# A change to a kernel

A Trainium2 kernel in raw Bass. Each change is traced through the code before it is run; then its result is given, and at the end why.

## The inputs

From the reference program:

~~~python
kernel_name = 'mk_macaron_d1_jaxref_r8_c6a4de'
~~~

The reference program's inputs, by name, type and shape:

~~~text
L0_attn_x: float32 [8, 1024, 128]
L0_attn_Wq: float32 [128, 128]
L0_attn_Wk: float32 [128, 128]
L0_attn_Wv: float32 [128, 128]
L0_attn_Wo: float32 [128, 128]
L0_attn_bo: float32 [128]
L0_ffn_Wg: float32 [8, 128, 512]
L0_ffn_Wu: float32 [8, 128, 512]
L0_ffn_Wd: float32 [8, 512, 128]
~~~

## The kernel

This version passes the check below. Parts that the changes do not touch are left out, as marked.

~~~python
from collections import defaultdict
from contextlib import ExitStack
import concourse.bass as bass
from concourse import mybir
P = 128
F32 = mybir.dt.float32
F16 = mybir.dt.float16
BF16 = mybir.dt.bfloat16
I32 = mybir.dt.int32
ALU = mybir.AluOpType
ACT = mybir.ActivationFunctionType
AX = mybir.AxisListType
LN_EPS = 1e-5
ATT_EPS = 1e-5
HEADS = 16
W_EXP = 4
MIN_EXP = 40
H_EXP = 2 * (7 + W_EXP + 1) - 15
SQUARE_EXP = 20
F_EXP = 14
D_EXP = 8
F_H_EXP = 2 * (F_EXP + 4) - 15
EXP_MASK = 0x7F800000
LAG = 4
ATT_STEP = 102
NORM_LEAD = 15
OWED = {-3: 1, -2: 2, -1: 3, 0: 4, 1: 1, 2: -1, 3: -1, 4: -1, 5: -1}
QUIET = range(-4, 1)
TURNED = 8
SPARE = 680
ROWS_FROM = 20
def macaron_program(nc, x_d, wq_d, wk_d, wv_d, wo_d, bo_d, wg_d, wu_d, wd_d, out_d):
    B, L, E = x_d.shape
    X, _, FF = wg_d.shape
    D = E // HEADS
    T = 512
    TT = T // P
    BB = L // T
    NB = B * BB
    SL = FF // P
    NC = X * SL
    NP = 4
    CUTS = (0, SL, 2 * SL, 4 * SL, NC)
    NZ = len(CUTS) - 1
    assert E == P and BB == 2 and FF % P == 0 and L % T == 0 and X % NP == 0
    MAXIMA = [(1, "root_power", 3), (2, "root_unscale", 3), (2, "root_scale", 3), (3, "group_scales", 1), (3, "w_max", (0, 2)), (2, "w_max", (2, 1)), (7, "w_scale", 4), (8, "w_max", (1, 2)), (9, "w_max", (2, 2)),
              (11, "w_scale", 5), (16, "w_max", (0, 3)),
              (17, "w_max", (0, 4)), (18, "w_max", (1, 3)), (20, "w_max", (1, 4)), (21, "w_max", (2, 3)),
              (22, "w_max", (2, 4)), (22, "w_rows", 6), (25, "w_scale", 6), (40, "h_scales", 0)]
    WARM = (9, 1, 1)
    SPREADS = [(3, 3), (5, 4), (11, 5), (25, 6)]
    LATE = {("g", 1): 3, ("u", 1): 4, ("d", 1): 9, ("g", 2): 12, ("u", 2): 13, ("g", 3): 15, ("u", 3): 16, ("d", 2): 17}
    VECTOR_LOW = {(w, x): SL * x + (16 if x >= 4 else 8) + v for w, v in (("g", -5), ("u", -4), ("d", 1)) for x in range(4 - (w == "d"), X)}
    VECTOR_LOW.update({("g", 2): 13, ("u", 2): 14, ("d", 2): 19, ("g", 1): 4, ("u", 1): 5})
    order = [(1, 0), (1, 1), (1, 2), (1, 3), (2, 0), (1, 4), (2, 1), (1, 5), (2, 2), (1, 6), (1, 7)]
    order += [(2, b) for b in range(3, B)]
    segs = [(f, b * BB + j) for f, b in order for j in range(BB)]
    seg_of = {fb: s for s, fb in enumerate(segs)}
    NS = len(segs)
    NU = NS * NC
    parts = [(s, CUTS[z], CUTS[z + 1]) for z in range(NZ) for s in range(2)] + [(s, 0, NC) for s in range(2, NS - 1)]
    parts += [(NS - 1, 0, ROWS_FROM), (NS - 1, ROWS_FROM, NC)]
    units = [(s, c) for s, c0, c1 in parts for c in range(c0, c1)]
    starts, ends_at, u = [], [], 0
    for s, c0, c1 in parts:
        starts.append(u)
        u += c1 - c0
        ends_at.append(u)
    seg_end = {s: u for (s, _, _), u in zip(parts, ends_at)}
    NE = len(parts)
    R0 = 2 * NZ - 2
    NF, N_ALL = seg_end[0], seg_end[1]
    assert B == 8 and len(seg_of) == 2 * NB
    pe_at, act_at, dve_at, pool_at, sp_at = (defaultdict(list) for _ in range(5))
    load, pair, held = defaultdict(int), {}, {}
    def room(t, n):
        share = {t: min(n, SPARE - load[t])}
        if share[t] < min(n, 192):
            return None
        while sum(share.values()) < n:
            t += 1
            share[t] = min(n - sum(share.values()), SPARE)
            if load[t] + share[t] > SPARE:
                return None
        return share
# ... lines 86 to 98 left out
    def gpsimd(t, kind, i, units):
        while any(t + k in pair for k in range(units)):
            t += 1
        pair.update({t + k: "pool" for k in range(units)})
        pool_at[t].append((kind, i))
        return t + units
    def take(t, kind, i, then=None):
        while t in held or t + 1 in held or (then and room(t + 1, T + 64) is None):
            t += 1
        held[t] = held[t + 1] = (kind, i)
        pe_at[t].append((kind, i))
        if then:
            vector(t + 1, then, i, T + 64)
        return t
    normed = {"": 0, "att_": 0}
    def layer_norm(t, i, of):
        t = vector(t, of + "stats", i, SPARE)
        t = vector(t, of + "aggr", i, SPARE // 2)
        pool_at[t].append((of + "rstd", i))
        t = max(t + 2, normed[of])
        for j in range(TT):
            act_at[t + j].append((of + "norm", TT * i + j))
        act_at[t + TT].append((of + "hi", i))
        t = gpsimd(t + TT + 1, of + "lo", i, 1)
        sp_at[t].append((of + "T", i))
        normed[of] = t
        return t + 1
    evacs = []
    def results(t, e):
        evacs.append((t - 1, "down", e))
        t = vector(t, "turn", e, T + 64)
        sp_at[t].append(("turn_out", e))
        pool_at[t + 3].append(("resid", e))
        return t + 6
    load.update({t: -(T + 64) for t in range(NF)})
    def first_use(x):
        return units.index((0, SL * x))
# ... lines 136 to 153 left out
    def blocks_of(b):
        return range(b * BB, (b + 1) * BB)
# ... lines 156 to 212 left out
        for half in range(2):
# ... lines 214 to 216 left out
        for half in range(2):
# ... lines 218 to 262 left out
    FIRST, LAST = -1, NU + LAG + 8
# ... lines 264 to 269 left out
    down_in, made = defaultdict(list), 0
# ... lines 271 to 282 left out
    with ExitStack() as ctx:
        def sb(name, shape, dt=F32):
            return ctx.enter_context(nc.sbuf_tensor(name, shape, dt))
        wg_hi, wg_lo = sb("wg_hi", [P, NC * P], F16), sb("wg_lo", [P, NC * P], F16)
        wu_hi, wu_lo = sb("wu_hi", [P, NC * P], F16), sb("wu_lo", [P, NC * P], F16)
        wd_hi, wd_lo = sb("wd_hi", [P, NC * P], F16), sb("wd_lo", [P, NC * P], F16)
        x_tok = sb("x_tok", [P, NB * TT, E])
        n_raw = NC * P
        NR = 3
# ... lines 292 to 294 left out
        raw_g, raw_u, raw_d = (arena[:, i * n_raw:(i + 1) * n_raw] for i in range(3))
# ... lines 296 to 303 left out
        def ring(name, i):
            return part[name][:, i % NR * L:(i % NR + 1) * L]
        NHF = 4
        def h_sb(n):
            return arena[:, 3 * n_raw + n % NHF * T:3 * n_raw + (n % NHF + 1) * T]
        silu_sb = sb("silu_sb", [P, 3, T])
        NH = 8
# ... lines 311 to 313 left out
        NX = 2
        xn, xa = sb("xn", [P, NX, 2, T], F16), sb("xa", [P, BB, 2, T], F16)
        xn_hi, xn_lo, xa_hi, xa_lo = xn[:, :, 0, :], xn[:, :, 1, :], xa[:, :, 0, :], xa[:, :, 1, :]
        xn_tok = sb("xn_tok", [P, 2, T])
        half_tok = sb("half_tok", [P, 4, 2, T], F16)
        stats = sb("stats", [P, 4, TT, 6])
# ... lines 320 to 323 left out
        ident, ones = sb("ident", [P, P]), sb("ones", [P, P])
# ... lines 325 to 332 left out
        def col(i):
            return scal[:, i:i + 1]
        def cells(j, k, m=1):
            return scal[:, 16 * j + k:16 * j + k + m]
        amax_row, amax_all, pow2, scale, unscale = ([cells(j, k) for k in range(16)] for j in range(5))
        G, U, DN, Q, K, V, O = (0, 3, 6, 9), (1, 4, 7, 10), (2, 5, 8, 11), 12, 13, 14, 15
        def zone(x):
            return sum(SL * x >= cut for cut in CUTS[1:-1])
# ... lines 341 to 343 left out
        def group(n):
            return sum(units[n][1] >= cut for cut in CUTS[1:-1])
        raw_of = (raw_g, raw_u, raw_d)
        PIECES = [(0, 1), (1, 2), (2, 4), (4, 6), (6, 8)]
        def piece(w, i):
            a, b = PIECES[i]
            return raw_of[w][:, a * FF:b * FF]
        psum = [ctx.enter_context(nc.psum_tensor(f"bank{i}", [P, T], F32)) for i in range(8)]
        NG, NUP = 3, 3
        gate_ps, up_ps, down_ps, misc_ps = psum[0:3], psum[3:6], psum[6], psum[7]
        rep_d = nc.dram_tensor("rep_scratch", (B, 2, P, L), F32, kind="Internal").ap()
        term_d = nc.dram_tensor("term_scratch", (B, D, P, P), F32, kind="Internal").ap()
        turn_d = nc.dram_tensor("turn_scratch", (NE + NB, T, E), F32, kind="Internal").ap()
        rden_d = nc.dram_tensor("rden_scratch", (B, HEADS, L), F32, kind="Internal").ap()
        sems = {}
        def sem(name):
            if name not in sems:
                sems[name] = ctx.enter_context(nc.semaphore(name))
            return sems[name]
        x_rows = x_d.rearrange("b l e -> (b l) e")
        out_rows = out_d.rearrange("b l e -> (b l) e")
        def block_rows(rows, blk):
            return rows[blk * T:(blk + 1) * T, :].rearrange("(t p) e -> p t e", p=P)
        def x_block(blk):
            return x_tok[:, blk * TT:(blk + 1) * TT, :]
        def x_flat(blk):
            return x_block(blk).rearrange("p t e -> p (t e)")
        def cols(j, n=T):
            return slice(j * n, (j + 1) * n)
        def by_vector(w, x):
            return x == 0 or (w, x) in VECTOR_LOW
        def low_of(w, x):
            return sem(f"w{w}_lo" if by_vector(w, x) else f"w{w}_lo_pool")
        def low_count(w, x):
            return sum(by_vector(w, y) == by_vector(w, x) for y in range(x + 1))
        SPREAD = [(0, 1), (1, 1), (2, 1), (3, 2), (5, 1), (6, 3), (9, 3)]
        NROOT = 4
        def scaled_by(w, z):
            return "gud".index(w) + 1 if z == 0 else z + 3 + (w == "d" or z > 1)
        def top_half(j):
            return amax_row[j].bitcast(BF16)[:, 1:2].to_broadcast([P, P])
        def added(r):
            return 16 * (r // D * (D - 1) + r % D)
        block = ctx.enter_context(nc.Block())
        @block.sync
        def _(sp):
            def load_x(blk):
                sp.dma_start(x_block(blk), block_rows(x_rows, blk)).then_inc(sem(f"x_in{blk}"), 16)
            def turn_out(kind, i, to):
                sp.wait_ge(sem("turn"), evac[kind, i])
                for k in range(P // Q32):
                    sp.dma_start(turn_d[to, :, cols(k, Q32)].rearrange("(s p) n -> p s n", p=Q32),
                                 turn_sb[cols(k, Q32), :].rearrange("p (s n) -> p s n", n=Q32)
                                 ).then_inc(sem("turn_out"), 16)
            load_x(0)
            def load_w(w, i):
                pair = slice(*PIECES[i])
                if w < 2:
                    sp.dma_start(piece(w, i).rearrange("p (x f) -> p x f", f=FF),
                                 (wg_d, wu_d)[w][pair, :, :].rearrange("x e f -> e x f")).then_inc(sem(f"w{w}_in{i}"), 16)
                else:
                    sp.dma_start(piece(w, i).rearrange("p (c e) -> p c e", e=E),
                                 wd_d[pair, :, :].rearrange("x (j p) e -> p (x j) e", p=P)).then_inc(sem(f"w{w}_in{i}"), 16)
# ... lines 407 to 491 left out
        def _(pe):
            def take_turn(kind, i):
                before = turn[kind, i] - 1
                if before >= 0:
                    was, k = turns[before]
                    pe.wait_ge(sem(consumer[was]), k + 1)
            def spread(i):
                k, m = SPREAD[i]
                if i < NROOT:
                    pe.wait_ge(sem("w_square"), k + m)
                elif i < NROOT + 2:
                    pe.wait_ge(sem("w_max"), 3 * (i - NROOT) + 1)
                else:
                    pe.wait_ge(sem("w_row"), 1)
                if i >= NROOT:
                    take_turn("spread", i)
                elif i:
                    pe.wait_ge(sem("root_power"), i)
                for j in range(m):
                    if i < NROOT:
                        made = pe.matmul(misc_ps[:, k + j:k + j + 1], ones_half[:, :], amax_row[k + j].bitcast(BF16)[:, 1:2], start=True, stop=True)
                        continue
                    made = pe.matmul(misc_ps[:, cols(j, P)], top_half(k + j), ident_half[:, :], start=True, stop=True)
                made.then_inc(sem("spread"), 1)
            def norm_T(s):
                if s:
                    pe.wait_ge(sem("lo_first"), 1)
                    pe.wait_ge(sem("norm_late"), 6)
                for t in range(TT):
                    if s == 0:
                        pe.wait_ge(sem(("norm", "norm_late")[t // 2]), t % 2 + 1)
                    made = pe.transpose(down_ps[:, cols(t, P)], xn_tok[:, 0, cols(t, P)], ident[:, :])
                made.then_inc(sem("norm_T"), 1)
            def firsts():
                pe.wait_ge(sem("xn_hi"), 1)
                for n in range(NG):
                    if n == 0:
                        pe.wait_ge(sem("wg_first"), 1)
                    elif n == NG - 1:
                        pe.wait_ge(sem("wg_hi"), 1)
                    pe.matmul(gate_ps[n][:, :], wg_hi[:, cols(n, P)], xn_hi[:, 0, :], start=True, stop=False)
                spread(1)
                pe.wait_ge(sem("wg_lo"), 1)
                for n in range(NG):
                    pe.matmul(gate_ps[n][:, :], wg_lo[:, cols(n, P)], xn_hi[:, 0, :], start=False, stop=False)
                spread(2)
                pe.wait_ge(sem("lo_first"), 1)
                for n in range(NG):
                    pe.matmul(gate_ps[n][:, :], wg_hi[:, cols(n, P)], xn_lo[:, 0, :], start=False, stop=True).then_inc(sem("gate"), 1)
                for n in range(NG):
                    if n == 0:
                        pe.wait_ge(sem("wu_first"), 1)
                    elif n == NG - 1:
                        pe.wait_ge(sem("wu_hi"), 1)
                    pe.matmul(up_ps[n][:, :], wu_hi[:, cols(n, P)], xn_hi[:, 0, :], start=True, stop=False)
                    pe.matmul(up_ps[n][:, :], wu_hi[:, cols(n, P)], xn_lo[:, 0, :], start=False, stop=False)
                norm_T(1)
                pe.wait_ge(sem("wu_lo"), 1)
                for n in range(NG):
                    pe.matmul(up_ps[n][:, :], wu_lo[:, cols(n, P)], xn_hi[:, 0, :], start=False, stop=True).then_inc(sem("up"), 1)
            def gate_high(n):
                s, c = units[n]
                i, bank = s % NX, gate_ps[n % NG]
                if c == 0:
                    pe.wait_ge(sem("lo_first"), 2) if s == 1 else pe.wait_ge(sem(f"xn_T{i}"), 16 * (s // NX))
                if s == 0 and c % SL == 0:
                    pe.wait_ge(sem("wg_hi"), c // SL + 1)
                if n >= NG:
                    pe.wait_ge(sem("silu"), n - NG + 1)
                pe.matmul(bank[:, :], wg_hi[:, cols(c, P)], xn_hi[:, i, :], start=True, stop=False)
                pe.matmul(bank[:, :], wg_hi[:, cols(c, P)], xn_lo[:, i, :], start=False, stop=False)
            def gate_low(n):
                s, c = units[n]
                if s == 0 and c % SL == 0:
                    pe.wait_ge(low_of("g", c // SL), low_count("g", c // SL))
                pe.matmul(gate_ps[n % NG][:, :], wg_lo[:, cols(c, P)], xn_hi[:, s % NX, :], start=False, stop=True
                          ).then_inc(sem("gate"), 1)
            def up(n):
                s, c = units[n]
                i, bank = s % NX, up_ps[n % NUP]
                if s == 0 and c % SL == 0:
                    pe.wait_ge(sem("wu_hi"), c // SL + 1)
                if n >= NF + NUP:
                    pe.wait_ge(sem("h_lo"), n - NUP - NF + 1)
                elif n >= NUP:
                    pe.wait_ge(sem("h"), n - NUP + 1)
                pe.matmul(bank[:, :], wu_hi[:, cols(c, P)], xn_hi[:, i, :], start=True, stop=False)
                pe.matmul(bank[:, :], wu_hi[:, cols(c, P)], xn_lo[:, i, :], start=False, stop=False)
                if s == 0 and c % SL == 0:
                    pe.wait_ge(low_of("u", c // SL), low_count("u", c // SL))
                pe.matmul(bank[:, :], wu_lo[:, cols(c, P)], xn_hi[:, i, :], start=False, stop=True).then_inc(sem("up"), 1)
            def down(n):
                s, c = units[n]
                i = n % NH
                pe.wait_ge(sem("h_lo"), n - NF + 1) if n >= NF else pe.wait_ge(sem("h_lo_first"), n + 1)
                if s == 0 and c % SL == 0:
                    pe.wait_ge(sem("wd_hi"), c // SL + 1)
                if n == 0:
                    pe.wait_ge(sem("lo_first"), 2)
                if n and n in starts:
                    k = starts.index(n)
                    pe.wait_ge(sem("down_add"), k) if k <= 2 * NZ else pe.wait_ge(sem("down_evac"), k - 2 * NZ)
                first, last = n in starts, n + 1 in ends_at
                if n >= starts[-1]:
# ... lines 596 to 606 left out
                if s == 0 and c % SL == 0:
                    pe.wait_ge(low_of("d", c // SL), low_count("d", c // SL))
                pe.matmul(down_ps[:, :], wd_lo[:, cols(c, P)], h_hi[:, i, :], start=False, stop=last
                          ).then_inc(sem("down"), 1)
            def down_rows(n, half):
                c, i = units[n][1], n % NH
                first, last = n in starts, n + 1 in ends_at
                for t in (2 * half, 2 * half + 1):
                    out = (misc_ps, down_ps)[half][:, cols(t, P)]
                    pe.matmul(out, h_hi[:, i, cols(t, P)], wd_hi[:, cols(c, P)],
                              start=first and t % 2 == 0, stop=False)
                    pe.matmul(out, h_lo[:, i, cols(t, P)], wd_hi[:, cols(c, P)], start=False, stop=False)
                    made = pe.matmul(out, h_hi[:, i, cols(t, P)], wd_lo[:, cols(c, P)], start=False, stop=last and t % 2 == 1)
                return made
            def project(w, j):
                pe.matmul(misc_ps[:, :], watt_hi[w], xa_hi[:, j, :], start=True, stop=False)
                pe.matmul(misc_ps[:, :], watt_hi[w], xa_lo[:, j, :], start=False, stop=False)
                return pe.matmul(misc_ps[:, :], watt_lo[w], xa_hi[:, j, :], start=False, stop=True)
            def idle(k):
                for _ in range(k):
                    pe.matmul(gate_ps[0][:, 0:P], ones[:, :], ones[:, :], start=True, stop=True)
            pe.wait_ge(sem("pool_half"), 1)
            idle(WARM[0])
            pe.wait_ge(sem("pool_const"), 1)
            spread(0)
            idle(WARM[1])
            norm_T(0)
            idle(WARM[2])
            firsts()
            for n in range(FIRST, LAST):
                if NG <= n < NU:
                    gate_high(n)
                    gate_low(n)
                if NG <= n < NU:
                    up(n)
                for kind, i in pe_at[n]:
                    if kind == "spread":
                        spread(i)
                for i in down_in[n]:
                    down(i)
                for kind, i in pe_at[n]:
                    if kind == "norm_T":
                        norm_T(i)
                    elif kind == "proj_k":
                        pe.wait_ge(sem(f"xa_T{i % BB}"), 16 * (i // BB + 1))
                        pe.wait_ge(sem("watt_turned"), 16)
                        take_turn(kind, i)
                        project(1, i % BB).then_inc(sem("proj_k"), 1)
                    elif kind == "proj_q":
                        take_turn(kind, i)
                        project(0, i % BB).then_inc(sem("proj_q"), 1)
                    elif kind == "proj_v":
                        take_turn(kind, i)
                        project(2, i % BB).then_inc(sem("proj_v"), 1)
                    elif kind == "wo":
                        pe.wait_ge(sem("out_lo"), i // BB + 1)
                        take_turn(kind, i)
                        j = cols(i % BB)
# ... lines 665 to 675 left out
        def _(act):
            def norm(blk, t, k, out, of=0):
                act.activation(xn_tok[:, of, cols(t, P)], x_tok[:, blk * TT + t, :], ACT.Identity,
                               bias=shift[:, k, t:t + 1], scale=rstd[:, k, t:t + 1]).then_inc(sem(out), 1)
            def weight_high(w, hi, raw, of, x):
                z = zone(x)
                act.wait_ge(sem("w_scale"), scaled_by(w, z))
                act.activation(hi[:, cols(x, FF)], raw[:, cols(x, FF)], ACT.Copy, scale=scale[of[z]]
                               ).then_inc(sem(f"w{w}_hi"), 1)
                if not by_vector(w, x):
                    act.activation(raw[:, cols(x, FF)], raw[:, cols(x, FF)], ACT.Copy, scale=scale[of[z]]
                                   ).then_inc(sem(f"w{w}_scaled"), 1)
            def square(j):
                x, w = divmod(j, 3)
                act.wait_ge(sem(f"w{w}_in{x}"), 16)
                if j:
                    act.wait_ge(sem("w_square"), j)
                act.activation(down_sb[:, :], raw_of[w][:, cols(x, FF)], ACT.Square, scale=2.0 ** -SQUARE_EXP,
                               accum_out=amax_row[j]).then_inc(sem("w_square"), 1)
            def silu(n):
                act.wait_ge(sem("gate"), n + 1)
                if n >= 3:
                    act.wait_ge(sem("h"), n - 2)
                act.activation(silu_sb[:, n % 3, :], gate_ps[n % NG][:, :], ACT.Silu, scale=unscale[G[group(n)]]
                               ).then_inc(sem("silu"), 1)
            def high(n):
                act.wait_ge(sem("h"), n + 1)
                if n >= NH:
                    act.wait_ge(sem("down"), n - NH + 1)
                act.activation(h_hi[:, n % NH, :], up_ps[n % NUP][:, :] if n >= NF else h_sb(n), ACT.Copy).then_inc(sem("h_hi"), 1)
            def down_evac(e):
                act.wait_ge(sem("down"), ends_at[e])
                act.wait_ge(sem("turn"), evac["down", e] - 1)
                act.wait_ge(sem("out_scale"), NZ + 1)
                act.activation(down_sb[:, :], down_ps[:, :], ACT.Copy, scale=out_scale[NZ]).then_inc(sem("down_evac"), 1)
            act.wait_ge(sem("pool_half"), 1)
            act.activation(warm[:, :], minus_half[:, :], ACT.Silu)
            square(G[0])
            act.wait_ge(sem("shift"), 1)
            for t in range(2):
                norm(0, t, 0, "norm")
            act.wait_ge(sem("w_scale"), 1)
            j = cols(1, FF // 2)
            act.activation(wg_hi[:, j], raw_g[:, j], ACT.Copy, scale=scale[G[0]]).then_inc(sem("wg_hi"), 1)
            act.wait_ge(sem("norm_T"), 1)
            act.activation(xn_hi[:, 0, :], down_ps[:, :], ACT.Copy).then_inc(sem("xn_hi"), 1)
            square(U[0])
            square(DN[0])
            act.wait_ge(sem("w_scale"), 2)
            for half, made in ((0, "wu_first"), (1, "wu_hi")):
                j = cols(half, FF // 2)
                act.activation(wu_hi[:, j], raw_u[:, j], ACT.Copy, scale=scale[U[0]]).then_inc(sem(made), 1)
            weight_high("d", wd_hi, raw_d, DN, 0)
            silu(0)
            silu(1)
            square(G[1])
            act.wait_ge(sem("norm_T"), 2)
            act.activation(xn_hi[:, 1, :], down_ps[:, :], ACT.Copy).then_inc(sem("xn_hi"), 1)
            square(U[1])
            silu(2)
            for n in range(FIRST, LAST):
                if n - LAG in ends_at[2 * NZ:-1]:
                    down_evac(ends_at.index(n - LAG))
                if 3 <= n < NU:
                    silu(n)
                if 0 <= n - 1 < NU:
                    high(n - 1)
                for kind, i in act_at[n]:
                    if kind == "wg_hi":
                        weight_high("g", wg_hi, raw_g, G, i)
                    elif kind == "wu_hi":
                        weight_high("u", wu_hi, raw_u, U, i)
                    elif kind == "wd_hi":
                        weight_high("d", wd_hi, raw_d, DN, i)
                    elif kind == "norm":
                        k, t = divmod(i, TT)
                        if t == 0:
                            act.wait_ge(sem("shift"), k)
                            act.wait_ge(sem("lo"), k - 2) if k > 2 else act.wait_ge(sem("norm_T"), k)
                        norm(segs[k][1], t, k % 2, "norm")
                    elif kind == "hi":
                        act.wait_ge(sem("norm"), TT * (i - 1) + 2)
                        if i >= 4:
                            act.wait_ge(sem(f"xn_T{i % NX}"), 16 * ((i - 2) // NX))
                        act.activation(half_tok[:, i % 2, 0, :], xn_tok[:, 0, :], ACT.Copy).then_inc(sem("hi"), 1)
                    elif kind == "att_norm":
                        a, t = divmod(i, TT)
# ... lines 763 to 767 left out
                    elif kind == "att_hi":
                        act.wait_ge(sem("att_norm"), TT * (i + 1))
                        if i >= BB:
                            act.wait_ge(sem(f"xa_T{i % BB}"), 16 * (i // BB))
                        act.activation(half_tok[:, 2 + i % 2, 0, :], xn_tok[:, 1, :], ACT.Copy).then_inc(sem("att_hi"), 1)
                    elif kind == "k_evac":
                        b, j = divmod(i, BB)
# ... lines 775 to 779 left out
                        act.activation(ka[:, cols(j)], misc_ps[:, :], ACT.Copy, scale=unscale[K])
                        act.activation(kl[:, cols(j)], misc_ps[:, :], ACT.Relu, scale=unscale[K]).then_inc(sem("k_evac"), 1)
                    elif kind == "q_evac":
                        b, j = divmod(i, BB)
# ... lines 784 to 787 left out
                        act.activation(qa[:, cols(j)], misc_ps[:, :], ACT.Copy, scale=unscale[Q])
                        act.activation(ql[:, cols(j)], misc_ps[:, :], ACT.Relu, scale=unscale[Q]).then_inc(sem("q_evac"), 1)
                    elif kind == "v_evac":
                        b, j = divmod(i, BB)
                        act.wait_ge(sem("proj_v"), i + 1)
                        if b > 1:
                            act.wait_ge(sem("k_v"), BB * D * (b - 1))
                        act.activation(v_T[:, cols(b % 2 * BB + j)], misc_ps[:, :], ACT.Copy).then_inc(sem("v_evac"), 1)
                    elif kind == "out_hi":
                        act.wait_ge(sem("att_out"), BB * (i // BB + 1))
                        j = cols(i % BB)
                        act.activation(out_hi[:, j], num[:, j], ACT.Copy).then_inc(sem("out_hi"), 1)
                    elif kind == "wo_evac":
                        act.wait_ge(sem("wo"), i + 1)
# ... lines 802 to 820 left out
        def _(dve):
            def norm_stats(blk, k, out):
                for t in range(TT):
                    made = dve.bn_stats(stats[:, k, t, :], x_tok[:, blk * TT + t, :])
                made.then_inc(sem(out), 1)
            def norm_aggr(k, done, value, out):
                dve.wait_ge(sem(done), value)
                for t in range(TT):
                    made = dve.bn_aggr(mean_var[:, k, t, :], stats[:, k, t, :])
                made.then_inc(sem(out), 1)
            def piece_max(w, i, to):
                dve.wait_ge(sem(f"w{w}_in{i}"), 16)
                dve.tensor_reduce(to, piece(w, i), AX.X, ALU.max, apply_absolute_value=True).then_inc(sem("w_max"), 1)
            def norm_eps(blk, part, value):
                dve.wait_ge(sem("mean_lead"), value)
                dve.tensor_scalar(var_eps[:, blk, part], mean_var[:, blk, part, 1], LN_EPS, None, ALU.add).then_inc(sem("eps_lead"), 1)
            def norm_shift():
                dve.wait_ge(sem("rstd_lead"), 1)
                dve.scalar_tensor_tensor(shift[:, 0, 0:2], mean_var[:, 0, 0:2, 0], -1.0, rstd[:, 0, 0:2],
                                         ALU.mult, ALU.mult).then_inc(sem("shift"), 1)
            def norm_late(blk, t):
                dve.wait_ge(sem("rstd_lead"), 2 * blk + t // 2 + 1)
                if blk:
                    dve.wait_ge(sem("norm_T"), 1)
                dve.tensor_scalar(xn_tok[:, 0, cols(t, P)], x_tok[:, blk * TT + t, :], mean_var[:, blk, t, 0:1],
                                  rstd[:, blk, t:t + 1], ALU.subtract, ALU.mult).then_inc(sem("norm_late"), 1)
            def lead_stats(blk, t):
                return dve.bn_stats(stats[:, blk, t, :], x_tok[:, blk * TT + t, :])
            def lead_aggr(blk, t):
                return dve.bn_aggr(mean_var[:, blk, t, :], stats[:, blk, t, :])
            def row_maxima(i):
                k, m = SPREAD[i]
                dve.wait_ge(sem("w_max"), 10)
                dve.tensor_reduce(cells(0, k, m), amax_part[:, :, :], AX.X, ALU.max).then_inc(sem("w_row"), 1)
            def root_power(i):
                k, m = SPREAD[i]
                dve.wait_ge(sem("spread"), i + 1)
                for j in range(m):
                    made = dve.tensor_scalar(pow2[k + j].bitcast(I32), misc_ps[:, k + j:k + j + 1].bitcast(I32), 24, 23,
                                             ALU.logical_shift_right, ALU.logical_shift_left)
                made.then_inc(sem("root_power"), 1)
            def root_unscale(i):
                k, m = SPREAD[i]
                dve.wait_ge(sem("root_power"), i + 1)
                for j in range(k, k + m):
                    made = dve.tensor_scalar(unscale[j], pow2[j], 2.0 ** -124, 2.0 ** (64 + SQUARE_EXP - F_EXP), ALU.max, ALU.mult)
                made.then_inc(sem("root_unscale"), 1)
            def root_scale(i):
                k, m = SPREAD[i]
                dve.wait_ge(sem("root_unscale"), i + 1)
                dve.reciprocal(cells(3, k, m), cells(4, k, m)).then_inc(sem("w_scale"), 1)
            def take_scale(k, m, out):
                made = dve.tensor_reduce(cells(1, k, m), misc_ps[:, 0:m * P].rearrange("p (m q) -> p m q", q=P), AX.X, ALU.max)
                made.then_inc(sem("scale_step"), 1)
                chain["scale"] += 1
                dve.wait_ge(sem("scale_step"), chain["scale"])
                for j in range(k, k + m):
                    made = dve.tensor_scalar(pow2[j].bitcast(I32), amax_all[j].bitcast(I32), EXP_MASK, None, ALU.bitwise_and)
                made.then_inc(sem("scale_step"), 1)
                chain["scale"] += 1
                dve.wait_ge(sem("scale_step"), chain["scale"])
                for j in range(k, k + m):
                    made = dve.tensor_scalar(unscale[j], pow2[j], 2.0 ** -MIN_EXP, 2.0 ** -(D_EXP if j == DN[1] else W_EXP), ALU.max, ALU.mult)
                made.then_inc(sem("scale_step"), 1)
                chain["scale"] += 1
                dve.wait_ge(sem("scale_step"), chain["scale"])
                dve.reciprocal(cells(3, k, m), cells(4, k, m)).then_inc(sem(out), 1)
            def weight_scale(i):
                dve.wait_ge(sem("spread"), i + 1)
                take_scale(*SPREAD[i], "w_scale")
            def group_scales(z):
                dve.wait_ge(sem("w_scale"), scaled_by("u", z))
                exp = F_H_EXP if z < 2 else H_EXP
                dve.tensor_scalar(h_first[z], scale[G[z]], 2.0 ** -exp, None, ALU.mult)
                dve.tensor_scalar(gu_unscale[z], unscale[G[z]], unscale[U[z]], 0.5 * 2.0 ** exp, ALU.mult, ALU.mult
                                  ).then_inc(sem("h_first"), 1)
            def group_out(z):
                dve.wait_ge(sem("w_scale"), scaled_by("d", z))
                dve.wait_ge(sem("h_first"), z + 1)
                dve.tensor_scalar(out_scale[z], gu_unscale[z], unscale[DN[z]], None, ALU.mult).then_inc(sem("out_scale"), 1)
            def weight_low(w, hi, lo, raw, of, x):
                dve.wait_ge(sem(f"w{w}_hi"), x + 1)
                dve.scalar_tensor_tensor(lo[:, cols(x, FF)], raw[:, cols(x, FF)], scale[of[zone(x)]], hi[:, cols(x, FF)],
                                         ALU.mult, ALU.subtract).then_inc(low_of(w, x), 1)
            def h(n):
                dve.wait_ge(sem("silu"), n + 1)
                dve.wait_ge(sem("up"), n + 1)
                if n in starts[0:2 * NZ:2]:
                    dve.wait_ge(sem("h_first"), group(n) + 1)
                elif n == N_ALL:
                    dve.wait_ge(sem("h_scales"), 1)
                if NHF <= n < NF:
                    dve.wait_ge(sem("h_lo_first"), n - NHF + 1)
                dve.scalar_tensor_tensor(up_ps[n % NUP][:, :] if n >= NF else h_sb(n), silu_sb[:, n % 3, :],
                                         (h_scale if n >= N_ALL else h_first)[group(n)],
                                         up_ps[n % NUP][:, :],
                                         ALU.mult, ALU.mult).then_inc(sem("h"), 1)
            def low(n):
                dve.wait_ge(sem("h_hi"), n + 1)
                dve.tensor_tensor(h_lo[:, n % NH, :], up_ps[n % NUP][:, :], h_hi[:, n % NH, :], ALU.subtract
                                  ).then_inc(sem("h_lo"), 1)
            def down_add(e):
# ... lines 923 to 926 left out
                if z == 0:
                    dve.wait_ge(sem("wu_hi"), 1)
                    dve.tensor_scalar(total, down_ps[:, :], out_scale[z], None, ALU.mult).then_inc(sem("down_add"), 1)
                    return
                dve.wait_ge(sem("down_add"), e - 1)
# ... lines 932 to 935 left out
                dve.scalar_tensor_tensor(down_sb[:, :] if e >= R0 else total, down_ps[:, :], out_scale[z], total,
                                         ALU.mult, ALU.add).then_inc(sem("down_add"), 1)
            def turn_squares(kind, i):
                if evac[kind, i] > 1:
                    dve.wait_ge(sem("turn_out"), 16 * (P // Q32) * (evac[kind, i] - 1))
                dve.transpose(turn_sb[:, :], down_sb[:, :]).then_inc(sem("turn"), 1)
            chain = {"scale": 0}
            dve.wait_ge(sem("x_in0"), 16)
            lead_stats(0, 0)
            lead_stats(0, 1).then_inc(sem("stats_lead"), 1)
            lead_stats(0, 2)
            dve.wait_ge(sem("stats_lead"), 1)
            lead_aggr(0, 0)
            lead_aggr(0, 1).then_inc(sem("mean_lead"), 1)
            lead_stats(0, 3).then_inc(sem("stats"), 1)
            norm_eps(0, slice(0, 2), 1)
            dve.wait_ge(sem("stats"), 1)
            lead_aggr(0, 2)
            lead_aggr(0, 3).then_inc(sem("mean_lead"), 1)
            norm_eps(0, slice(2, 4), 2)
            norm_shift()
            root_power(0)
            dve.wait_ge(sem("x_in1"), 16)
            lead_stats(1, 0)
            root_unscale(0)
            lead_stats(1, 1).then_inc(sem("stats_lead"), 1)
            root_scale(0)
            norm_late(0, 2)
            norm_late(0, 3)
            dve.wait_ge(sem("stats_lead"), 2)
            lead_aggr(1, 0)
            lead_aggr(1, 1).then_inc(sem("mean_lead"), 1)
            j = cols(0, FF // 2)
            dve.wait_ge(sem("w_scale"), 1)
            dve.tensor_scalar(wg_hi[:, j], raw_g[:, j], scale[G[0]], None, ALU.mult).then_inc(sem("wg_first"), 1)
            norm_eps(1, slice(0, 2), 3)
            dve.wait_ge(sem("wg_first"), 1)
            weight_low("g", wg_hi, wg_lo, raw_g, G, 0)
            dve.wait_ge(sem("xn_hi"), 1)
            dve.tensor_tensor(xn_lo[:, 0, :], down_ps[:, :], xn_hi[:, 0, :], ALU.subtract).then_inc(sem("lo_first"), 1)
            lead_stats(1, 2)
            root_power(1)
            lead_stats(1, 3).then_inc(sem("stats"), 1)
            root_unscale(1)
            lead_aggr(1, 2)
            root_scale(1)
            dve.wait_ge(sem("stats"), 2)
            lead_aggr(1, 3).then_inc(sem("mean_lead"), 1)
            norm_late(1, 0)
            norm_eps(1, slice(2, 4), 4)
            norm_late(1, 1)
            root_power(2)
            group_scales(0)
            root_unscale(2)
            root_scale(2)
            group_out(0)
            norm_late(1, 2)
            norm_late(1, 3)
            weight_low("u", wu_hi, wu_lo, raw_u, U, 0)
            weight_low("d", wd_hi, wd_lo, raw_d, DN, 0)
            h(0)
            dve.wait_ge(sem("xn_hi"), 2)
            dve.tensor_tensor(xn_lo[:, 1, :], down_ps[:, :], xn_hi[:, 1, :], ALU.subtract).then_inc(sem("lo_first"), 1)
            h(1)
            for n in range(FIRST, LAST):
                if 2 <= n < NU:
                    h(n)
                if n - LAG + 1 in ends_at[:2 * NZ]:
                    down_add(ends_at.index(n - LAG + 1))
                if NF <= n - 1 < NU:
                    low(n - 1)
                for kind, i in dve_at[n]:
                    if kind == "w_max":
                        w, j = i
                        piece_max(w, j, amax_row[3 * j + w] if j < 3 else amax_part[:, w, j - 3:j - 2])
                    elif kind == "wg_lo":
                        weight_low("g", wg_hi, wg_lo, raw_g, G, i)
                    elif kind == "wu_lo":
                        weight_low("u", wu_hi, wu_lo, raw_u, U, i)
                    elif kind == "wd_lo":
                        weight_low("d", wd_hi, wd_lo, raw_d, DN, i)
                    elif kind == "root_power":
                        root_power(i)
                    elif kind == "root_unscale":
                        root_unscale(i)
                    elif kind == "root_scale":
                        root_scale(i)
                    elif kind == "group_scales":
                        group_scales(i)
# ... lines 1025 to 1049 left out
                    elif kind == "turn":
                        dve.wait_ge(sem("down_add"), i + 1) if i < 2 * NZ else dve.wait_ge(sem("down_evac"), i - 2 * NZ + 1)
                        turn_squares("down", i)
                    elif kind == "wo_turn":
                        dve.wait_ge(sem("wo_evac"), i + 1)
                        turn_squares("wo", i)
                    elif kind == "resid":
                        dve.wait_ge(sem("resid"), 16 * (NE - 1 - R0))
                        for half in range(2):
                            j = cols(half, T // 2)
                            x = x_flat(segs[-1][1])[:, j]
                            dve.wait_ge(sem("down_rows"), half + 1)
                            dve.scalar_tensor_tensor(x, (misc_ps, down_ps)[half][:, j], out_scale[NZ], x, ALU.mult, ALU.add
                                                     ).then_inc(sem("resid_last"), 1)
# ... lines 1064 to 1102 left out
                    elif kind == "recip":
                        b, half = divmod(i, 2)
                        dve.wait_ge(sem("den_eps"), b + 1)
                        dve.reciprocal(den_all[:, cols(half, P // 2)], den_all[:, cols(half, P // 2)]).then_inc(sem("recip"), 1)
                    elif kind == "watt_max":
                        for j in (2 * i, 2 * i + 1):
# ... lines 1109 to 1111 left out
                    elif kind == "watt_scale":
                        dve.wait_ge(sem("watt_spread"), 1)
                        take_scale(Q, 4, "watt_scale")
                        dve.wait_ge(sem("watt_scale"), 1)
                        dve.tensor_tensor(out_unscale, unscale[V], unscale[O], ALU.mult).then_inc(sem("out_unscale"), 1)
                    elif kind == "watt_lo":
                        dve.wait_ge(sem("watt_hi"), i + 1)
                        dve.scalar_tensor_tensor(watt_half[:, 4 + i, :], watt_raw[i][:, :], scale[Q + i], watt_half[:, i, :],
                                                 ALU.mult, ALU.subtract).then_inc(sem("watt_lo"), 1)
        @block.gpsimd
        def _(pool):
            def row_scale(k, of, i):
                pool.wait_ge(sem(of + "mean_var"), i + 1 if of else i - 1)
                pool.tensor_scalar(var_eps[:, k, :], mean_var[:, k, :, 1], LN_EPS, None, ALU.add).then_inc(sem("pool_step"), 1)
                pool.tensor_scalar(shift[:, k, :], mean_var[:, k, :, 0], -1.0, None, ALU.mult)
                chain["step"] += 1
                pool.wait_ge(sem("pool_step"), chain["step"])
                pool.tensor_tensor(rstd[:, k, :], var_eps[:, k, :], minus_half[:, :], ALU.pow).then_inc(sem("pool_step"), 1)
                chain["step"] += 1
                pool.wait_ge(sem("pool_step"), chain["step"])
                pool.tensor_tensor(shift[:, k, :], shift[:, k, :], rstd[:, k, :], ALU.mult).then_inc(sem(of + "shift"), 1)
            chain = {"step": 0}
            def weight_low(w, hi, lo, raw, x):
                pool.wait_ge(sem(f"w{w}_scaled"), low_count(w, x))
                pool.tensor_tensor(lo[:, cols(x, FF)], raw[:, cols(x, FF)], hi[:, cols(x, FF)], ALU.subtract
                                   ).then_inc(low_of(w, x), 1)
            def low(n):
                pool.wait_ge(sem("h_hi"), n + 1)
                if n >= NH:
                    pool.wait_ge(sem("down"), n - NH + 1)
                pool.tensor_tensor(h_lo[:, n % NH, :], h_sb(n), h_hi[:, n % NH, :], ALU.subtract).then_inc(sem("h_lo_first"), 1)
            pool.memset(ident[:, :], 0.0).then_inc(sem("pool_zero"), 1)
            pool.memset(ident_half[:, :], 0.0).then_inc(sem("pool_zero"), 1)
            pool.memset(ones[:, :], 1.0)
# ... lines 1146 to 1235 left out
_INS = ['L0_attn_x', 'L0_attn_Wq', 'L0_attn_Wk', 'L0_attn_Wv', 'L0_attn_Wo', 'L0_attn_bo',
        'L0_ffn_Wg', 'L0_ffn_Wu', 'L0_ffn_Wd']
def kernel(**inputs):
# ... lines 1239 to 1244 left out
    for name in _INS:
        a = _np.ascontiguousarray(inputs[name])
        arrays[f"in_{name}"] = a
        args.append(nc.dram_tensor(f"in_{name}", a.shape, _mybir.dt.from_np(a.dtype), kind="ExternalInput").ap())
    shape = inputs['L0_attn_x'].shape
    out = nc.dram_tensor("out_0", shape, _mybir.dt.float32, kind="ExternalOutput").ap()
# ... lines 1251 to 1254 left out
~~~

## The check

Each version is built for the chip and then run in the instruction-level simulator with its race detector on. The run must end, and the outputs must be finite and agree with the reference within bounds. A version can fail by a data race, a semaphore race, a deadlock, NaN or inf, wrong values, a read of memory that it has not written, or a refusal by the build. The simulator fills memory that was never written with NaN and refuses most reads of bytes that still belong to an earlier tile. The race detector takes semaphore waits and drains, with what follows from them, as order. Queue order serves between TensorE's matmuls and transposes, except in the row-tile case below; on another engine it does not order a compute instruction's write after an earlier compute instruction's read, whatever the distance. It also counts as data races, when nothing orders them, two engines on one PSUM bank and 32-partition quadrant, reads included; two matmuls from different row tiles of one tiling mode into one bank and quadrant; and two Pool instructions in which different Q7 cores both read or both write the same 16 partitions, the cores being counted from each operand's start partition. A wait on an engine's compute instruction covers its earlier compute instructions. Most reads of SBUF or PSUM bytes last written under another tensor's name are refused, padding included.

## Change 1, to the kernel above

~~~diff
--- before.py
+++ after.py
@@ -43,12 +43,12 @@
     CUTS = (0, SL, 2 * SL, 4 * SL, NC)
     NZ = len(CUTS) - 1
     assert E == P and BB == 2 and FF % P == 0 and L % T == 0 and X % NP == 0
-    MAXIMA = [(1, "root_power", 3), (2, "root_unscale", 3), (2, "root_scale", 3), (3, "group_scales", 1), (3, "w_max", (0, 2)), (2, "w_max", (2, 1)), (7, "w_scale", 4), (8, "w_max", (1, 2)), (9, "w_max", (2, 2)),
+    MAXIMA = [(2, "root_power", 3), (2, "root_unscale", 3), (2, "root_scale", 3), (3, "group_scales", 1), (3, "w_max", (0, 2)), (2, "w_max", (2, 1)), (7, "w_scale", 4), (8, "w_max", (1, 2)), (9, "w_max", (2, 2)),
               (11, "w_scale", 5), (16, "w_max", (0, 3)),
               (17, "w_max", (0, 4)), (18, "w_max", (1, 3)), (20, "w_max", (1, 4)), (21, "w_max", (2, 3)),
               (22, "w_max", (2, 4)), (22, "w_rows", 6), (25, "w_scale", 6), (40, "h_scales", 0)]
     WARM = (9, 1, 1)
-    SPREADS = [(3, 3), (5, 4), (11, 5), (25, 6)]
+    SPREADS = [(5, 4), (11, 5), (25, 6)]
     LATE = {("g", 1): 3, ("u", 1): 4, ("d", 1): 9, ("g", 2): 12, ("u", 2): 13, ("g", 3): 15, ("u", 3): 16, ("d", 2): 17}
     VECTOR_LOW = {(w, x): SL * x + (16 if x >= 4 else 8) + v for w, v in (("g", -5), ("u", -4), ("d", 1)) for x in range(4 - (w == "d"), X)}
     VECTOR_LOW.update({("g", 2): 13, ("u", 2): 14, ("d", 2): 19, ("g", 1): 4, ("u", 1): 5})
@@ -520,9 +520,13 @@
                 for t in range(TT):
                     if s == 0:
                         pe.wait_ge(sem(("norm", "norm_late")[t // 2]), t % 2 + 1)
-                    made = pe.transpose(down_ps[:, cols(t, P)], xn_tok[:, 0, cols(t, P)], ident[:, :])
+                    to = up_ps[NUP - 1] if s == 0 and t >= 2 else down_ps
+                    made = pe.transpose(to[:, cols(t, P)], xn_tok[:, 0, cols(t, P)], ident[:, :])
+                    if s == 0 and t == 1:
+                        made.then_inc(sem("norm_T_first"), 1)
                 made.then_inc(sem("norm_T"), 1)
             def firsts():
+                pe.wait_ge(sem("xn_first"), 1)
                 pe.wait_ge(sem("xn_hi"), 1)
                 for n in range(NG):
                     if n == 0:
@@ -534,10 +538,10 @@
                 pe.wait_ge(sem("wg_lo"), 1)
                 for n in range(NG):
                     pe.matmul(gate_ps[n][:, :], wg_lo[:, cols(n, P)], xn_hi[:, 0, :], start=False, stop=False)
-                spread(2)
                 pe.wait_ge(sem("lo_first"), 1)
                 for n in range(NG):
                     pe.matmul(gate_ps[n][:, :], wg_hi[:, cols(n, P)], xn_lo[:, 0, :], start=False, stop=True).then_inc(sem("gate"), 1)
+                spread(2)
                 for n in range(NG):
                     if n == 0:
                         pe.wait_ge(sem("wu_first"), 1)
@@ -545,10 +549,10 @@
                         pe.wait_ge(sem("wu_hi"), 1)
                     pe.matmul(up_ps[n][:, :], wu_hi[:, cols(n, P)], xn_hi[:, 0, :], start=True, stop=False)
                     pe.matmul(up_ps[n][:, :], wu_hi[:, cols(n, P)], xn_lo[:, 0, :], start=False, stop=False)
-                norm_T(1)
                 pe.wait_ge(sem("wu_lo"), 1)
                 for n in range(NG):
                     pe.matmul(up_ps[n][:, :], wu_lo[:, cols(n, P)], xn_hi[:, 0, :], start=False, stop=True).then_inc(sem("up"), 1)
+                norm_T(1)
             def gate_high(n):
                 s, c = units[n]
                 i, bank = s % NX, gate_ps[n % NG]
@@ -637,6 +641,8 @@
                 if NG <= n < NU:
                     gate_high(n)
                     gate_low(n)
+                if n == SL:
+                    spread(3)
                 if NG <= n < NU:
                     up(n)
                 for kind, i in pe_at[n]:
@@ -717,8 +723,9 @@
             act.wait_ge(sem("w_scale"), 1)
             j = cols(1, FF // 2)
             act.activation(wg_hi[:, j], raw_g[:, j], ACT.Copy, scale=scale[G[0]]).then_inc(sem("wg_hi"), 1)
-            act.wait_ge(sem("norm_T"), 1)
-            act.activation(xn_hi[:, 0, :], down_ps[:, :], ACT.Copy).then_inc(sem("xn_hi"), 1)
+            act.wait_ge(sem("norm_T_first"), 1)
+            j = cols(0, T // 2)
+            act.activation(xn_hi[:, 0, j], down_ps[:, j], ACT.Copy).then_inc(sem("xn_first"), 1)
             square(U[0])
             square(DN[0])
             act.wait_ge(sem("w_scale"), 2)
@@ -728,9 +735,9 @@
             weight_high("d", wd_hi, raw_d, DN, 0)
             silu(0)
             silu(1)
-            square(G[1])
             act.wait_ge(sem("norm_T"), 2)
             act.activation(xn_hi[:, 1, :], down_ps[:, :], ACT.Copy).then_inc(sem("xn_hi"), 1)
+            square(G[1])
             square(U[1])
             silu(2)
             for n in range(FIRST, LAST):
@@ -958,45 +965,54 @@
             dve.wait_ge(sem("x_in1"), 16)
             lead_stats(1, 0)
             root_unscale(0)
+            norm_late(0, 2)
+            root_scale(0)
+            norm_late(0, 3)
+            j = cols(0, FF // 2)
+            dve.wait_ge(sem("w_scale"), 1)
+            dve.tensor_scalar(wg_hi[:, j], raw_g[:, j], scale[G[0]], None, ALU.mult).then_inc(sem("wg_first"), 1)
             lead_stats(1, 1).then_inc(sem("stats_lead"), 1)
-            root_scale(0)
-            norm_late(0, 2)
-            norm_late(0, 3)
+            j = cols(1, T // 2)
+            dve.wait_ge(sem("norm_T"), 1)
+            dve.tensor_scalar(xn_hi[:, 0, j], up_ps[NUP - 1][:, j], 1.0, None, ALU.mult).then_inc(sem("xn_hi"), 1)
+            dve.wait_ge(sem("wg_first"), 1)
+            weight_low("g", wg_hi, wg_lo, raw_g, G, 0)
+            dve.wait_ge(sem("xn_first"), 1)
+            dve.wait_ge(sem("xn_hi"), 1)
+            for half, bank in enumerate((down_ps, up_ps[NUP - 1])):
+                j = cols(half, T // 2)
+                made = dve.tensor_tensor(xn_lo[:, 0, j], bank[:, j], xn_hi[:, 0, j], ALU.subtract)
+                if half == 0:
+                    root_power(1)
+            made.then_inc(sem("lo_first"), 1)
+            root_unscale(1)
             dve.wait_ge(sem("stats_lead"), 2)
             lead_aggr(1, 0)
             lead_aggr(1, 1).then_inc(sem("mean_lead"), 1)
-            j = cols(0, FF // 2)
-            dve.wait_ge(sem("w_scale"), 1)
-            dve.tensor_scalar(wg_hi[:, j], raw_g[:, j], scale[G[0]], None, ALU.mult).then_inc(sem("wg_first"), 1)
+            root_scale(1)
+            lead_stats(1, 2).then_inc(sem("stats_lead"), 1)
             norm_eps(1, slice(0, 2), 3)
-            dve.wait_ge(sem("wg_first"), 1)
-            weight_low("g", wg_hi, wg_lo, raw_g, G, 0)
-            dve.wait_ge(sem("xn_hi"), 1)
-            dve.tensor_tensor(xn_lo[:, 0, :], down_ps[:, :], xn_hi[:, 0, :], ALU.subtract).then_inc(sem("lo_first"), 1)
-            lead_stats(1, 2)
-            root_power(1)
             lead_stats(1, 3).then_inc(sem("stats"), 1)
-            root_unscale(1)
+            dve.wait_ge(sem("stats_lead"), 3)
             lead_aggr(1, 2)
-            root_scale(1)
+            root_power(2)
             dve.wait_ge(sem("stats"), 2)
             lead_aggr(1, 3).then_inc(sem("mean_lead"), 1)
+            root_unscale(2)
+            norm_eps(1, slice(2, 4), 4)
+            root_scale(2)
+            group_scales(0)
+            weight_low("u", wu_hi, wu_lo, raw_u, U, 0)
             norm_late(1, 0)
-            norm_eps(1, slice(2, 4), 4)
+            group_out(0)
             norm_late(1, 1)
-            root_power(2)
-            group_scales(0)
-            root_unscale(2)
-            root_scale(2)
-            group_out(0)
             norm_late(1, 2)
             norm_late(1, 3)
-            weight_low("u", wu_hi, wu_lo, raw_u, U, 0)
-            weight_low("d", wd_hi, wd_lo, raw_d, DN, 0)
             h(0)
             dve.wait_ge(sem("xn_hi"), 2)
             dve.tensor_tensor(xn_lo[:, 1, :], down_ps[:, :], xn_hi[:, 1, :], ALU.subtract).then_inc(sem("lo_first"), 1)
             h(1)
+            weight_low("d", wd_hi, wd_lo, raw_d, DN, 0)
             for n in range(FIRST, LAST):
                 if 2 <= n < NU:
                     h(n)
~~~

### Trace

**Step 1. The hunks, in order.**
- `MAXIMA`: `root_power` 3 moves from DVE slot 1 to slot 2. `SPREADS` loses `(3, 3)`, so no `take` slot or turn is booked for it.
- `norm_T`: for s = 0, transposes t = 2, 3 go to `up_ps[2]` and t = 0, 1 to `down_ps`. New semaphore `norm_T_first`.
- `firsts`: new wait on `xn_first`. `spread(2)` goes behind the `xn_lo` gate matmuls, `norm_T(1)` behind the `wu_lo` matmuls.
- PE loop: `spread(3)` at `n == SL`, between `gate_low` and `up`.
- ScalarE: writes only half 0 of `xn_hi[:, 0]`, incrementing `xn_first`. `square(G[1])` goes behind the copy for segment 1.
- VectorE prologue: reordered. It writes half 1 of `xn_hi[:, 0]`, splits `xn_lo` over two banks, and increments `stats_lead` to 3. `weight_low("d")` goes after `h(1)`.

**Step 2. Sizes.** In `firsts`, `wg_first` covers units 0 and 1, and unit 2 needs the second half, so FF // 2 = 256, FF = 512, SL = 4. `PIECES` ends at 8, so X = 8 and NC = 32. `parts` begins (0,0,4), (1,0,4), (0,4,8), so units 0–3 are segment 0, units 4–7 are segment 1 chunks 0–3, and unit 8 is (0, 4).

**Step 3. Does the split transpose put the right columns in each bank?** t = 0, 1 fill `down_ps` columns 0–255, and t = 2, 3 fill `up_ps[2]` columns 256–511. ScalarE reads `down_ps[:, cols(0, 256)]` after `norm_T_first >= 1`. VectorE reads `up_ps[NUP - 1][:, cols(1, 256)]` after `norm_T >= 1`. The zip in the `xn_lo` loop pairs half 0 with `down_ps` and half 1 with `up_ps[2]`. All columns agree. An fp16 output in SBUF from an fp32 PSUM input is allowed for VectorE.

**Step 4. Bank conflicts on `down_ps` and `up_ps[2]`?** While ScalarE reads `down_ps`, PE writes `up_ps[2]`, another bank. VectorE reads `down_ps` only after `dve.wait_ge(sem("xn_first"), 1)`, so the ScalarE read is over. PE's first `up_ps[2]` matmul comes after `pe.wait_ge(sem("lo_first"), 1)`; that increment sits on the second subtraction, behind both VectorE reads. It has `start=True`, so the transposes' bits do no harm. `norm_T(1)` rewrites `down_ps` after the same wait, which carries the `xn_first` wait with it. No pair is left open.

**Step 5. Are both halves of `xn_hi` ready for PE and VectorE?** PE waits `xn_first >= 1` and `xn_hi >= 1`. VectorE waits for both too, its own write included, which closes the same-engine read-after-write. The `xn_hi` semaphore now has two incrementing engines: VectorE first, ScalarE second. Can ScalarE's increment satisfy the `>= 1` waits? ScalarE's needs `norm_T >= 2`, and PE reaches `norm_T(1)` only after passing `xn_hi >= 1` and `lo_first >= 1`, the latter following VectorE's own wait. The order is fixed.

**Step 6. Does `root_power(1)` inside the loop, before `lo_first`, lock up?** It waits for `spread >= 2`. PE issues `spread(1)` after the three `wg_hi` matmuls, before it asks for `wg_lo` or `lo_first`. Its needs are `w_square >= 2`, from `square(U[0])` right after `xn_first`, and `root_power >= 1`. Unit 2 needs `wg_hi >= 1`, which ScalarE gives after `w_scale >= 1`. `made` still names the second `tensor_tensor`, since `root_power` has its own local.

**Step 7. `spread(2)` and the rest of the prologue.** `spread(2)` waits `w_square >= 3` and `root_power >= 2`; both precede. VectorE's `root_power(2)` comes after `lo_first`, so no cycle. ScalarE's `wu_hi` needs `w_scale >= 2` (`root_scale(1)`, earlier), and `weight_high("d")` needs 3 (`root_scale(2)`, which waits on nothing from that point of ScalarE). `weight_low("u")` waits `wu_hi >= 1`, which also orders its read of `scale[U[0]]`. PE's low up matmuls then go, and `norm_T(1)` waits `norm_late >= 6`: two for segment 0 plus four, all before `h(0)`.
`h(0)` needs `silu >= 1`, `up >= 1` and `h_first >= 1`, all free of `norm_T(1)`. ScalarE's `silu(0)` and `silu(1)` need gates 1 and 2, then `norm_T >= 2`. VectorE then waits `xn_hi >= 2`. Everything advances.

**Step 8. Statistics.** `lead_stats(1, 1)` makes `stats_lead` 2 and the first aggregates wait 2. `lead_stats(1, 2)` makes 3, and `lead_aggr(1, 2)` waits 3. `lead_stats(1, 3)` gives `stats` 2, waited for by `lead_aggr(1, 3)`. `mean_lead` reaches 3 and 4, matching `norm_eps`. `norm_late(1, 0)` reads `mean_var` behind `rstd_lead >= 3`. Its Pool producer is left out, but it can only follow `eps_lead`, and the order of those increments is kept. `norm_late(1, t)` also waits `norm_T >= 1` before overwriting `xn_tok`.

**Step 9. Is `spread(3)` at n = 4 behind something that needs it?** It feeds `root_power(3)`, then `w_scale` 4, then `weight_high("g", 1)` and `wg_hi` 2. Does `gate_high(4)` wait for `wg_hi >= 2`? Unit 4 is (1, 0), so the `s == 0` test fails. It waits `lo_first >= 2` and `silu >= 2`, both from prologues. `wg_hi >= 2` is first asked at n = 8. `up(3)` wants `h >= 1`; `up(4)`, behind the spread, wants 2. VectorE stops at slot 2 after `h(2)`, which needs `silu >= 3` and `up >= 3`, both met. `spread(3)` needs `w_square >= 5`, given by `square(U[1])` ahead of `silu(2)`, and `root_power >= 3` from the prologue. ScalarE's slot-3 `weight_high` waits on the same chain but owes nothing to n ≤ 4: gate 4 needs only `silu` 2. Closed.

**Step 10. `misc_ps` after the lost turn.** `spread(4)` at slot 5 may now be the first turn, with no wait from `take_turn`. Could it write while `root_power(3)` reads? It still waits `w_max >= 1`. The first `w_max` is `(2, "w_max", (2, 1))`, and `root_power` 3 stands at slot 2 earlier in `MAXIMA`, so it is earlier in VectorE's order if entries are appended in list order. A wait on a later VectorE instruction covers it. The move from slot 1 keeps it ahead. The booking loop is left out. The `spread` count also stays right: 4 at n = 4, 5 at n ≥ 5.

**Step 11. Remaining moved reads.** `weight_low("d", 0)` after `h(1)` waits `wd_hi >= 1`; `down(0)` waits for its result, and VectorE needs nothing from `down` before it. `group_scales(0)` waits `w_scale >= 2`, `group_out(0)` waits 3 and `h_first` 1. `square(G[1])` still waits `w_square >= 3` and reuses `down_sb` only on ScalarE.

**Step 12. Weighing.** No fault was followed to an end. The riskiest new access is the transpose into `up_ps[2]`, closed by `pe.wait_ge(sem("lo_first"), 1)`. Next is `spread(3)` behind `gate_high(4)`, closed by unit 4 being in segment 1. What remains uncertain is the left-out slot booking now that `SPREADS` has lost `(3, 3)`. The forecast is that the version passes.

Verdict before the run: it passes the check (chance of passing: 84 in 100).

### Result

The version passed the check.

## Why change 1 passed

A near version failed with a data race:

~~~text
RaceCondition: Single-core race (core 0)
READ(stats) without proper synchronization with prior op WRITE(stats) which is DVE instruction #28, but this READ is only synchronized with DVE instructions through #27.
Prior Instruction I-20997 : DVE BNStats out=[dt.float32@stats_set+36:[[96, 128], [1, 6]]] in=[dt.float32@x_tok_set+768:[[8192, 128], [1, 128]]] 
Current Instruction I-21003 : DVE BNStatsAggregate out=[dt.float32@mean_var_set+12:[[32, 128], [1, 2]]] in=[dt.float32@stats_set+36:[[96, 128], [1, 6]]] 
~~~

From that version to this one:

~~~diff
--- before.py
+++ after.py
@@ -539,8 +539,8 @@
                 for n in range(NG):
                     pe.matmul(gate_ps[n][:, :], wg_lo[:, cols(n, P)], xn_hi[:, 0, :], start=False, stop=False)
-                spread(2)
                 pe.wait_ge(sem("lo_first"), 1)
                 for n in range(NG):
                     pe.matmul(gate_ps[n][:, :], wg_hi[:, cols(n, P)], xn_lo[:, 0, :], start=False, stop=True).then_inc(sem("gate"), 1)
+                spread(2)
                 for n in range(NG):
                     if n == 0:
@@ -983,14 +983,16 @@
                 j = cols(half, T // 2)
                 made = dve.tensor_tensor(xn_lo[:, 0, j], bank[:, j], xn_hi[:, 0, j], ALU.subtract)
+                if half == 0:
+                    root_power(1)
             made.then_inc(sem("lo_first"), 1)
-            root_power(1)
+            root_unscale(1)
             dve.wait_ge(sem("stats_lead"), 2)
             lead_aggr(1, 0)
             lead_aggr(1, 1).then_inc(sem("mean_lead"), 1)
-            root_unscale(1)
-            lead_stats(1, 2)
             root_scale(1)
+            lead_stats(1, 2).then_inc(sem("stats_lead"), 1)
             norm_eps(1, slice(0, 2), 3)
             lead_stats(1, 3).then_inc(sem("stats"), 1)
+            dve.wait_ge(sem("stats_lead"), 3)
             lead_aggr(1, 2)
             root_power(2)
~~~

The likeliest break was the read of `stats` for block 1, row group 2. `lead_aggr(1, 2)` reads what `lead_stats(1, 2)` wrote on the same VectorE queue. That write now increments `stats_lead` to 3, and `dve.wait_ge(sem("stats_lead"), 3)` stands before the read.

The near version has neither part. Its message names `stats_set+36` (24 × 1 + 6 × 2), source `x_tok_set+768` ((4 + 2) × 128) and `mean_var_set+12` (8 × 1 + 2 × 2), exactly this pair. `root_scale(1)` follows the write but waits for `root_unscale(1)`, issued before it, likely instruction #27. `norm_eps(1, slice(0, 2), 3)` waits for an earlier aggregate. So the wait coverage stops at #27, and the write is #28.

In the starting kernel `root_power(1)` came after `lead_stats(1, 2)`, and `root_unscale(1)` waited for `root_power >= 2` before `lead_aggr(1, 2)`. Since a wait on an engine's compute instruction covers its earlier compute instructions, that protected the pair. Reordering removed this cover; the new increment and wait restore it directly.

The deciding rule is in the message and the check. The Trainium skill's VectorE page agrees: the DRAIN does not make a same-engine read-after-write safe.

On a chip. No chip run of this version is shown, and a pass in the simulator leaves that open.

The trace in hindsight. Step 8 decided it: "`lead_stats(1, 2)` makes 3, and `lead_aggr(1, 2)` waits 3." It did not say that the old cover through `root_power` was gone, and step 12 ranked `up_ps[2]` and `spread(3)` as riskier without naming this pair.

Step 3 says "The zip in the `xn_lo` loop"; the code uses `enumerate((down_ps, up_ps[NUP - 1]))`. The pairing it states is correct.

Step 8 rested on the left-out Pool producer of `rstd_lead`. Steps 10 and 12 rested on the left-out slot booking. The pass settles in the checker the doubts about that booking after `SPREADS` lost an entry, and about `spread(3)` at `n == SL`.

To carry over. When VectorE instructions are reordered, check for each read of a result made on the same engine that an explicit drain stands between them, or some wait that targets that producer, a later compute instruction of the engine, or an instruction that another engine issued after waiting for one of these. A wait on an instruction issued before the producer does not cover it, even if the wait itself stands after it.
